# A change to a kernel

A Trainium2 kernel in raw Bass. Each change is traced through the code before it is run; then its result is given, and at the end why.

## The inputs

From the reference program:

~~~python
kernel_name = 'mk_adj_resnorm_d2_adj_512_52d435'
~~~

The reference program's inputs, by name, type and shape:

~~~text
x: float32 [128, 128, 512]
adj: int32 [128, 128, 128]
L0_gnn_W1: float32 [512, 1024]
L0_gnn_att_src1: float32 [4, 256]
L0_gnn_att_dst1: float32 [4, 256]
L0_gnn_b1: float32 [1024]
L0_gnn_W2: float32 [1024, 512]
L0_gnn_att_src2: float32 [1, 512]
L0_gnn_att_dst2: float32 [1, 512]
L0_gnn_b2: float32 [512]
L1_gnn_W: float32 [512, 512]
L1_gnn_a: float32 [1024, 1]
~~~

## The kernel

This version passes the check below. Parts that the changes do not touch are left out, as marked.

~~~python
from contextlib import ExitStack
import concourse.bass as bass
from concourse import mybir
F32 = mybir.dt.float32
F32R = mybir.dt.float32r
BF16 = mybir.dt.bfloat16
I32 = mybir.dt.int32
ALU = mybir.AluOpType
ACT = mybir.ActivationFunctionType
AX = mybir.AxisListType
P = 128
MASKED = -9e15
SLOPE = 0.2
EPS = 1e-5
def resnorm_gat_kernel(nc, x, x_t, adj_t, w1, a_src1, a_dst1, b1, w2, a_src2, a_dst2, b2, w3, a3, out):
    B, N, D = x.shape
    H, F = a_src1.shape
    HF = H * F
    assert N == P and D % P == 0 and F == 256 and D == 512
    KT1, KT2, KT3 = D // P, HF // P, D // P
    C1 = HF + 2 * H
    C1P = C1 // 3
# ... lines 23 to 26 left out
    LOOP_FROM, LOOP_TO, STEPS = 6, B - 4, B + 4
    with ExitStack() as ctx:
        def sb(name, shape, dt=F32):
            return ctx.enter_context(nc.sbuf_tensor(name, shape, dt))
        def sem(name):
            return ctx.enter_context(nc.semaphore(name))
        ident = sb("ident", [P, P])
        not_eye = sb("not_eye", [P, P], BF16)
        w1_hi, w1_lo = sb("w1_hi", [P, KT1, C1], F32R), sb("w1_lo", [P, KT1, C1], F32R)
        w2_hi, w2_lo = sb("w2_hi", [P, KT2, C2], F32R), sb("w2_lo", [P, KT2, C2], F32R)
        w3_hi, w3_lo = sb("w3_hi", [P, KT3, C2], F32R), sb("w3_lo", [P, KT3, C2], F32R)
        b1_rows = sb("b1_rows", [P, C1])
# ... lines 39 to 45 left out
        mask0, mask1 = sb("mask0", [P, 2, N], BF16), sb("mask1", [P, 2, N], BF16)
        mask_t = sb("mask_t", [P, N], BF16)
        att1, att2, att3 = sb("att1", [P, 2 * H]), sb("att2", [P, 2]), sb("att3", [P, 2])
        xl = sb("xl", [P, C1])
        xl_hi, xl_lo = sb("xl_hi", [P, HF], F32R), sb("xl_lo", [P, HF], F32R)
        z1, e1, p1 = sb("z1", [P, H * N]), sb("e1", [P, H * N]), sb("p1", [P, H, N])
        p1_hi, p1_lo = sb("p1_hi", [P, H, N], F32R), sb("p1_lo", [P, H, N], F32R)
        nmax1 = sb("nmax1", [P, H])
        den1, rden1 = sb("den1", [P, H]), sb("rden1", [P, H])
        p1_n = sb("p1_n", [P, H, N])
        neg, ex, h = sb("neg", [P, HF]), sb("ex", [P, HF]), sb("h", [P, HF])
        ht_hi, ht_lo = sb("ht_hi", [P, HF], F32R), sb("ht_lo", [P, HF], F32R)
        x2 = sb("x2", [P, C2])
        x2_hi, x2_lo = sb("x2_hi", [P, C2], F32R), sb("x2_lo", [P, C2], F32R)
# ... lines 60 to 62 left out
        den2, rden2 = sb("den2", [P, 1]), sb("rden2", [P, 1])
        y2, x1 = sb("y2", [P, D]), sb("x1", [P, 2, D])
# ... lines 65 to 67 left out
        z3, e3, p3 = sb("z3", [P, N]), sb("e3", [P, N]), sb("p3", [P, N])
        p3_hi, p3_lo = sb("p3_hi", [P, N], F32R), sb("p3_lo", [P, N], F32R)
        nmax3 = sb("nmax3", [P, 1])
        den3, rden3 = sb("den3", [P, 1]), sb("rden3", [P, 1])
        relu3, x1_relu3, y3 = sb("relu3", [P, D]), sb("x1_relu3", [P, D]), sb("y3", [P, D])
        res = sb("res", [P, 2, D])
        ln2, ln3 = sb("ln2", [P, 16]), sb("ln3", [P, 16])
        wide = ctx.enter_context(nc.psum_tensor("wide", [P, 3, 512], F32))
        pair = ctx.enter_context(nc.psum_tensor("pair", [P, 2, 512], F32))
        heads = ctx.enter_context(nc.psum_tensor("heads", [P, 2, 512], F32))
        score = ctx.enter_context(nc.psum_tensor("score", [P, 512], F32))
        vectors1_in, vectors2_in, vectors3_in, bias_in = map(
            sem, ("vectors1_in", "vectors2_in", "vectors3_in", "bias_in"))
        raw_in = [sem(f"raw_in_{u}") for u in range(KT1 + KT2 // 2 + KT3 // 2)]
        xt_in, x_in_s, adj_in, res_out = (
# ... lines 83 to 85 left out
        wa_hi_made, wa_lo_made = sem("wa_hi_made"), sem("wa_lo_made")
        (xt_hi_s, xt_lo_s, x_b2_s, mask_t_s, mask0_s, mask1_s) = map(
            sem, ("xt_hi_s", "xt_lo_s", "x_b2_s", "mask_t_s", "mask0_s", "mask1_s"))
        (xw1_s, bcast1_s, pt1_s, av1_s, ht_s) = map(sem, ("xw1_s", "bcast1_s", "pt1_s", "av1_s", "ht_s"))
        (hw2_s, bcast2_s, pt2_s, av2_s, x1t_s) = map(sem, ("hw2_s", "bcast2_s", "pt2_s", "av2_s", "x1t_s"))
        (xw3_s, bcast3_s, av3_s) = map(sem, ("xw3_s", "bcast3_s", "av3_s"))
        (att1_s, xl_s, xl_hi_s, xl_lo_s) = map(sem, ("att1_s", "xl_s", "xl_hi_s", "xl_lo_s"))
        (nmax1_s, z1_s, e1_s, p1_s, rden1_s, p1_hi_s, p1_lo_s) = map(
            sem, ("nmax1_s", "z1_s", "e1_s", "p1_s", "rden1_s", "p1_hi_s", "p1_lo_s"))
        (p1_n_s, neg_s, ex_s, h_s, ht_hi_s, ht_lo_s) = map(sem, ("p1_n_s", "neg_s", "ex_s", "h_s", "ht_hi_s", "ht_lo_s"))
        x2_s, wh_s = sem("x2_s"), sem("wh_s")
        (att2_s, x2_hi_s, x2_lo_s, nmax2_s, z2_s, e2_s, p2_s, rden2_s, p2_hi_s, p2_lo_s) = map(
            sem, ("att2_s", "x2_hi_s", "x2_lo_s", "nmax2_s", "z2_s", "e2_s", "p2_s",
                  "rden2_s", "p2_hi_s", "p2_lo_s"))
        (y2_s, bn2_s, mv2_s, ve2_s, lnv2_s, guess2_s, step2_s, factor2_s, rstd2_s, x1_s, x1_hi_s, x1_lo_s) = map(
            sem, ("y2_s", "bn2_s", "mv2_s", "ve2_s", "lnv2_s", "guess2_s", "step2_s", "factor2_s", "rstd2_s",
                  "x1_s", "x1_hi_s", "x1_lo_s"))
        (att3_s, wh_hi_s, wh_lo_s, nmax3_s, z3_s, e3_s, p3_s, rden3_s, p3_hi_s, p3_lo_s) = map(
            sem, ("att3_s", "wh_hi_s", "wh_lo_s", "nmax3_s", "z3_s", "e3_s", "p3_s",
                  "rden3_s", "p3_hi_s", "p3_lo_s"))
        (relu3_s, x1_relu3_s, y3_s, bn3_s, mv3_s, ve3_s, lnv3_s, guess3_s, step3_s, factor3_s, rstd3_s, res_s) = map(
            sem, ("relu3_s", "x1_relu3_s", "y3_s", "bn3_s", "mv3_s", "ve3_s", "lnv3_s", "guess3_s", "step3_s",
                  "factor3_s", "rstd3_s", "res_s"))
        def live(g):
            return not isinstance(g, int) or 0 <= g < B
        def is_step(i, n):
            return isinstance(i, int) and i == n
        def wait(eng, s, g, per=1, short=0):
            if not isinstance(g, int) or g >= 0:
                eng.wait_ge(s, g * per + (per - short))
# ... lines 116 to 118 left out
        def run(eng, step):
            for i in range(LOOP_FROM):
                step(i, i % 2)
            with eng.Fori(LOOP_FROM, LOOP_TO, 2) as i:
                step(i, 0)
                step(i + 1, 1)
            for i in range(LOOP_TO, STEPS):
                step(i, i % 2)
        a1_rows = (h, neg)
        a2_rows, a3_rows = res, x1
        scratch = (y3, relu3, x1_relu3)
        vectors1 = [(r[:, k * F:(k + 1) * F], k * F, F) for r in a1_rows for k in range(H)]
# ... lines 131 to 153 left out
            def rows(v, n):
                return v.unsqueeze(0).broadcast_to([P, n])
# ... lines 156 to 176 left out
            def step(i, c):
                load_x(i, c)
                load_xt(i + 2, c)
                load_adj(i + 1, 1 - c)
                if is_step(i, 0):
                    load_part(PARTS3[1])
                g = i - 4
                if live(g):
                    wait(sp, res_s, g)
                    sp.dma_start(out[g], res[:, c, :]).then_inc(res_out[c], 16)
# ... lines 187 to 206 left out
        def _(pe):
# ... lines 208 to 216 left out
            def xw1(g, c, kts):
                if not live(g):
                    return
                if kts[0] == 0:
                    if isinstance(g, int) and g == 0:
                        wait_weight(pe, PARTS1)
                    wait(pe, xt_hi_s, g)
                    wait(pe, xt_lo_s, g)
                    wait(pe, wh_s, g - 3)
                    wait(pe, p2_lo_s, g - 2)
                for k in kts:
                    mm = split_matmul(
                        [wide[:, ch, 0:C1P] for ch in range(3)], k, KT1,
                        (xt_hi[:, c, k * P:(k + 1) * P], xt_lo[:, c, k * P:(k + 1) * P]),
                        (lambda ch: w1_hi[:, k, ch * C1P:(ch + 1) * C1P],
                         lambda ch: w1_lo[:, k, ch * C1P:(ch + 1) * C1P]))
                if kts[-1] == KT1 - 1:
                    mm.then_inc(xw1_s, 1)
            def hw2(g, kts):
                if not live(g):
                    return
                if kts[0] == 0:
                    if isinstance(g, int) and g == 0:
                        wait_weight(pe, PARTS2)
                    wait(pe, y2_s, g - 1)
                    wait(pe, z3_s, g - 2)
                for k in kts:
                    if k in (0, KT2 // 2):
                        half = 1 if k == 0 else 0
                        wait(pe, ht_hi_s, g, 2, half)
                        wait(pe, ht_lo_s, g, 2, half)
                    mm = split_matmul(
                        [pair[:, ch, 0:C2P] for ch in range(2)], k, KT2,
                        (ht_hi[:, k * P:(k + 1) * P], ht_lo[:, k * P:(k + 1) * P]),
                        (lambda ch: w2_hi[:, k, ch * C2P:(ch + 1) * C2P],
                         lambda ch: w2_lo[:, k, ch * C2P:(ch + 1) * C2P]))
                if kts[-1] == KT2 - 1:
                    mm.then_inc(hw2_s, 1)
            def xw3(g, kts):
                if not live(g):
                    return
                if kts[0] == 0:
                    if isinstance(g, int) and g == 0:
                        wait_weight(pe, PARTS3)
                    wait(pe, x1_hi_s, g)
                    wait(pe, x1_lo_s, g)
                    if not isinstance(g, int) or g + 2 < B:
                        wait(pe, xl_s, g + 2)
                for k in kts:
                    mm = split_matmul(
                        [wide[:, ch, 0:C2P] for ch in range(2)], k, KT3,
                        (x1_hi[:, k * P:(k + 1) * P], x1_lo[:, k * P:(k + 1) * P]),
                        (lambda ch: w3_hi[:, k, ch * C2P:(ch + 1) * C2P],
                         lambda ch: w3_lo[:, k, ch * C2P:(ch + 1) * C2P]))
                if kts[-1] == KT3 - 1:
                    mm.then_inc(xw3_s, 1)
# ... lines 273 to 287 left out
            def bcast3(g):
                if live(g):
                    wait(pe, att3_s, g)
                    spread(pair[:, 1, :], att3, 1, bcast3_s)
            def pt1(g):
                if live(g):
                    wait(pe, p1_n_s, g)
                    for k in range(H):
                        mm = pe.transpose(score[:, k * N:(k + 1) * N], p1_n[:, k, :], ident[:, :])
                    mm.then_inc(pt1_s, 1)
            def pt2(g):
                if live(g):
                    wait(pe, p2_s, g)
                    pe.transpose(wide[:, 2, 0:N], p2[:, :], ident[:, :]).then_inc(pt2_s, 1)
            def av1(g):
                if live(g):
                    wait(pe, p1_hi_s, g)
                    wait(pe, xl_hi_s, g)
                    wait(pe, xl_lo_s, g)
                    wait(pe, y3_s, g - 3)
                    for k in range(H):
                        for n, v in enumerate((xl_hi, xl_lo)):
                            pe.matmul(heads[:, k // 2, (k % 2) * F:(k % 2 + 1) * F], p1_hi[:, k, :],
                                      v[:, k * F:(k + 1) * F], start=(k % 2 == 0 and n == 0), stop=False,
                                      skip_group_check=True)
                    wait(pe, p1_lo_s, g)
                    for k in range(H):
                        mm = pe.matmul(heads[:, k // 2, (k % 2) * F:(k % 2 + 1) * F], p1_lo[:, k, :],
                                       xl_hi[:, k * F:(k + 1) * F], start=False, stop=(k % 2 == 1),
                                       skip_group_check=True)
                        if k % 2 == 1:
                            mm.then_inc(av1_s, 1)
            def ht(g):
                if live(g):
                    for half in range(2):
                        wait(pe, h_s, g, 2, 0)
                        for k in range(4):
                            f = half * 4 + k
                            mm = pe.transpose(heads[:, half, k * P:(k + 1) * P], h[:, f * P:(f + 1) * P],
                                              ident[:, :])
                        mm.then_inc(ht_s, 1)
            def av_wide(dst, p_hi, p_lo, v_hi, v_lo, done):
                for n, (a, b) in enumerate(((p_hi, v_hi), (p_hi, v_lo), (p_lo, v_hi))):
                    mm = pe.matmul(dst, a[:, :], b[:, 0:D], start=(n == 0), stop=(n == 2))
                mm.then_inc(done, 1)
            def av2(g):
                if live(g):
# ... lines 335 to 339 left out
            def x1t(g, c):
                if live(g):
                    wait(pe, x1_s, g)
                    if not isinstance(g, int) or g + 2 < B:
                        wait(pe, xl_s, g + 2)
                    for k in range(KT3):
                        mm = pe.transpose(wide[:, 2, k * P:(k + 1) * P], x1[:, c, k * P:(k + 1) * P],
                                          ident[:, :])
                    mm.then_inc(x1t_s, 1)
            def av3(g):
                if live(g):
                    wait(pe, p3_hi_s, g)
                    wait(pe, p3_lo_s, g)
                    wait(pe, wh_hi_s, g)
                    wait(pe, wh_lo_s, g)
                    if not isinstance(g, int) or g + 2 < B:
                        wait(pe, ht_lo_s, g + 2, 2)
                    av_wide(heads[:, 0, :], p3_hi, p3_lo, wh_hi, wh_lo, av3_s)
            def step(i, c):
                xw1(i, c, [0])
                bcast3(i - 3)
                xw1(i, c, [1])
                ht(i - 1)
                xw1(i, c, [2, 3])
                hw2(i - 1, [0, 1])
                bcast1(i)
                av3(i - 3)
                hw2(i - 1, [2])
                x1t(i - 2, c)
                hw2(i - 1, [3, 4, 5, 6, 7])
                xw3(i - 2, [0])
                bcast2(i - 1)
                xw3(i - 2, [1])
                pt1(i)
                xw3(i - 2, [2, 3])
                pt2(i - 1)
                av1(i)
                av2(i - 1)
            run(pe, step)
        @block.scalar
        def _(act):
# ... lines 381 to 414 left out
            def x1_halves(g):
                if live(g):
                    wait(act, x1t_s, g)
                    wait(act, xw3_s, g - 1)
                    act.activation(x1_hi[:, :], wide[:, 2, :], ACT.Copy).then_inc(x1_hi_s, 1)
            def ht_halves(g):
                if live(g):
                    for half in range(2):
                        wait(act, ht_s, g, 2, 1 - half)
                        wait(act, hw2_s, g - 1)
                        act.activation(ht_hi[:, half * 512:(half + 1) * 512], heads[:, half, :],
                                       ACT.Copy, bias=-1.0).then_inc(ht_hi_s, 1)
            def xt_halves(g, c):
                if live(g):
                    wait_dma(act, xt_in, g, c)
                    wait(act, xw1_s, g - 2)
                    act.activation(xt_hi[:, c, :], xt[:, c, :], ACT.Copy).then_inc(xt_hi_s, 1)
            def root_guess(g, ln, ve_s, lnv_s, guess_s):
                if live(g):
                    wait(act, ve_s, g)
                    act.activation(ln[:, 9:10], ln[:, 8:9], ACT.Ln).then_inc(lnv_s, 1)
                    wait(act, lnv_s, g)
                    act.activation(ln[:, 10:11], ln[:, 9:10], ACT.Exp, scale=-0.5).then_inc(guess_s, 1)
# ... lines 438 to 447 left out
            def exp1(g):
                if live(g):
                    wait(act, e1_s, g)
                    wait(act, nmax1_s, g)
                    wait(act, p1_n_s, g - 1)
                    wait(act, rden1_s, g - 1)
                    for k in range(H):
                        act.activation(p1[:, k, :], e1[:, k * N:(k + 1) * N], ACT.Exp, bias=nmax1[:, k:k + 1],
                                       accum_out=den1[:, k:k + 1]).then_inc(p1_s, 1)
            def p1_halves(g):
                if live(g):
                    wait(act, pt1_s, g)
                    wait(act, av1_s, g - 1, 2)
                    act.activation(p1_hi[:, :, :].rearrange("p a b -> p (a b)"), score[:, :],
                                   ACT.Copy).then_inc(p1_hi_s, 1)
            def x2_copy(g):
                if live(g):
                    wait(act, att2_s, g)
                    wait(act, x2_lo_s, g - 1)
                    wait(act, x2_hi_s, g - 1)
                    act.activation(x2[:, :].rearrange("p (a b) -> p a b", a=2), pair[:, :, 0:C2P],
                                   ACT.Copy).then_inc(x2_s, 1)
# ... lines 470 to 474 left out
            def exp2(g):
                if live(g):
# ... lines 477 to 480 left out
                    act.activation(p2[:, :], e2[:, :], ACT.Exp, bias=nmax2[:, 0:1],
                                   accum_out=den2[:, 0:1]).then_inc(p2_s, 1)
            def p2_halves(g):
                if live(g):
                    wait(act, pt2_s, g)
                    wait(act, av2_s, g - 1)
                    act.activation(p2_hi[:, :], wide[:, 2, 0:N], ACT.Copy).then_inc(p2_hi_s, 1)
            def elu_negative(g, b):
                if live(g):
                    wait(act, av1_s, g, 2, 1 - b)
                    wait(act, ex_s, g - 1, 2)
                    cols = slice(b * 512, (b + 1) * 512)
                    act.activation(neg[:, cols], heads[:, b, :], ACT.Relu, scale=-1.0).then_inc(neg_s, 1)
                    wait(act, neg_s, g, 2, 1 - b)
                    wait(act, h_s, g - 1, 2)
                    act.activation(ex[:, cols], neg[:, cols], ACT.Exp, scale=-1.0).then_inc(ex_s, 1)
            def step(i, c):
                wh_halves(i - 3)
                xt_halves(i + 1, 1 - c)
                ht_halves(i - 1)
                root_guess(i - 2, ln2, ve2_s, lnv2_s, guess2_s)
                exp3(i - 3)
                xl_halves(i)
                x1_halves(i - 2)
                relu_part3(i - 3)
                exp1(i)
                if is_step(i, 0):
                    attention_hi(PARTS2)
                x2_copy(i - 1)
                x2_halves(i - 1)
                p1_halves(i)
                exp2(i - 1)
                p2_halves(i - 1)
                wh_copy(i - 2)
                root_guess(i - 3, ln3, ve3_s, lnv3_s, guess3_s)
                elu_negative(i, 0)
                elu_negative(i, 1)
                if is_step(i, 0):
                    weight_hi(PARTS3[1:])
                if is_step(i, 1):
                    attention_hi(PARTS3)
# ... lines 522 to 528 left out
        def _(dve):
            def attention_columns(us, vectors_in):
                dve.wait_ge(vectors_in, 16 if vectors_in is vectors3_in else 2 * 16)
                for u in us:
                    (_, _cols, _hi, _lo, wa, vectors), kt, n, _src, raw, _before, q = parts[u]
                    dve.wait_ge(raw_in[u], 16)
                    for t in range(n):
                        for j, (vec, at, length) in enumerate(vectors):
                            if q >= len(scratch):
                                dve.wait_ge(product_made, q - len(scratch) + 1)
                            dve.tensor_tensor_reduce(scratch[q % len(scratch)][:, 0:length],
                                                     raw[:, t, at:at + length], vec, 1.0, 0.0, ALU.mult,
                                                     ALU.add, wa[:, kt + t, j:j + 1]).then_inc(product_made, 1)
                            q += 1
            def masked_scores(g, z, src, att, mask, mask_s, bc_s, e_s, z_s, heads_of=1):
                if live(g):
                    wait(dve, bc_s, g)
                    wait(dve, mask_s, g)
                    wait(dve, e_s, g - 1)
                    for k in range(heads_of):
                        last = dve.scalar_tensor_tensor(
                            out=z[:, k * N:(k + 1) * N], in0=src[:, k * N:(k + 1) * N],
                            scalar=att[:, heads_of + k:heads_of + k + 1], in1=mask, op0=ALU.add, op1=ALU.add)
                    last.then_inc(z_s, 1)
            def negative_max(g, e, nmax, e_s, nmax_s, p_s, per):
                if live(g):
                    wait(dve, e_s, g)
                    wait(dve, p_s, g - 1, per)
                    dve.tensor_reduce(nmax, e, AX.X, ALU.max, negate=True).then_inc(nmax_s, 1)
            def leaky(g, z, e, z_s, e_s, p_s, per):
                if live(g):
                    wait(dve, z_s, g)
                    wait(dve, p_s, g - 1, per)
                    dve.scalar_tensor_tensor(out=e, in0=z, scalar=SLOPE, in1=z,
                                             op0=ALU.mult, op1=ALU.max).then_inc(e_s, 1)
# ... lines 564 to 566 left out
            def make_mask1(g, c):
                if live(g):
                    wait(dve, z3_s, g - 2)
                    mask_of(mask1[:, c, :], g, c, mask1_s)
            def make_mask_t(g, c):
                if live(g):
                    wait(dve, mask0_s, g - 1)
                    mask_of(mask_t[:, :], g, c, mask_t_s)
            def att_wh(g):
                if live(g):
                    wait(dve, xw3_s, g)
                    dve.tensor_copy(att3[:, :], wide[:, 1, S2:S2 + 2]).then_inc(att3_s, 1)
            def elu(g, b):
                if live(g):
                    wait(dve, ex_s, g, 2, 1 - b)
                    wait(dve, ht_s, g - 1, 2)
                    cols = slice(b * 512, (b + 1) * 512)
                    dve.scalar_tensor_tensor(out=h[:, cols], in0=heads[:, b, :], scalar=0.0, in1=ex[:, cols],
                                             op0=ALU.max, op1=ALU.add).then_inc(h_s, 1)
            def residual2(g, c):
                if live(g):
                    wait(dve, av2_s, g)
                    wait(dve, x_b2_s, g)
                    dve.scalar_tensor_tensor(out=y2[:, :], in0=pair[:, 0, :], scalar=rden2[:, 0:1],
                                             in1=x_b2[:, c, :], op0=ALU.mult, op1=ALU.add).then_inc(y2_s, 1)
            def statistics(g, ln, y, y_s, bn_s):
                if live(g):
                    wait(dve, y_s, g)
                    dve.bn_stats(ln[:, 0:6], y[:, :]).then_inc(bn_s, 1)
            def mean_variance(g, ln, bn_s, mv_s):
                if live(g):
                    dve.wait_ge(bias_in, 2 * 16)
                    wait(dve, bn_s, g)
                    dve.bn_aggr(ln[:, 6:8], ln[:, 0:6]).then_inc(mv_s, 1)
            def add_eps(g, ln, mv_s, ve_s):
                if live(g):
                    wait(dve, mv_s, g)
                    dve.tensor_scalar(ln[:, 8:9], ln[:, 7:8], EPS, None, ALU.add).then_inc(ve_s, 1)
            def newton_step(g, ln, guess_s, step_s):
                if live(g):
                    wait(dve, guess_s, g)
                    dve.scalar_tensor_tensor(out=ln[:, 11:12], in0=ln[:, 10:11], scalar=ln[:, 10:11],
                                             in1=ln[:, 8:9], op0=ALU.mult, op1=ALU.mult).then_inc(step_s, 1)
            def newton_factor(g, ln, step_s, factor_s):
                if live(g):
                    wait(dve, step_s, g)
                    dve.tensor_scalar(ln[:, 12:13], ln[:, 11:12], -0.5, 1.5, ALU.mult,
                                      ALU.add).then_inc(factor_s, 1)
            def newton_root(g, ln, factor_s, rstd_s):
                if live(g):
                    wait(dve, factor_s, g)
                    dve.tensor_tensor(ln[:, 13:14], ln[:, 12:13], ln[:, 10:11], ALU.mult).then_inc(rstd_s, 1)
            def normalise2(g, c):
                if live(g):
                    wait(dve, rstd2_s, g)
                    wait(dve, x1_relu3_s, g - 2)
                    dve.tensor_scalar(x1[:, c, :], y2[:, :], ln2[:, 6:7], ln2[:, 13:14],
                                      ALU.subtract, ALU.mult).then_inc(x1_s, 1)
            def denominator(g, den, rden, p_s, per, used_s, rden_s):
                if live(g):
                    wait(dve, p_s, g, per)
                    wait(dve, used_s, g - 1)
                    dve.reciprocal(rden[:, :], den[:, :]).then_inc(rden_s, 1)
            def p3_rest(g):
                if live(g):
                    wait(dve, p3_hi_s, g)
                    wait(dve, av3_s, g - 1)
                    dve.scalar_tensor_tensor(out=p3_lo[:, :], in0=p3[:, :], scalar=rden3[:, 0:1], in1=p3_hi[:, :],
                                             op0=ALU.mult, op1=ALU.subtract).then_inc(p3_lo_s, 1)
# ... lines 636 to 640 left out
            def ht_rest(g, halves):
                if live(g):
                    for half in halves:
                        cols = slice(half * 512, (half + 1) * 512)
                        wait(dve, ht_hi_s, g, 2, 1 - half)
                        wait(dve, hw2_s, g - 1)
                        dve.scalar_tensor_tensor(out=ht_lo[:, cols], in0=heads[:, half, :], scalar=-1.0,
                                                 in1=ht_hi[:, cols], op0=ALU.add, op1=ALU.subtract).then_inc(ht_lo_s, 1)
            def residual3(g):
                if live(g):
                    wait(dve, x1_relu3_s, g)
                    dve.scalar_tensor_tensor(out=y3[:, :], in0=heads[:, 0, :], scalar=SLOPE, in1=x1_relu3[:, :],
                                             op0=ALU.mult, op1=ALU.add).then_inc(y3_s, 1)
            def normalise3(g, c):
                if live(g):
                    wait(dve, rstd3_s, g)
                    wait_dma(dve, res_out, g - 2, c)
                    dve.tensor_scalar(res[:, c, :], y3[:, :], ln3[:, 6:7], ln3[:, 13:14],
                                      ALU.subtract, ALU.mult).then_inc(res_s, 1)
            def att_xl(g):
                if live(g):
                    wait(dve, xw1_s, g)
                    wait(dve, bcast1_s, g - 1)
                    wait(dve, z1_s, g - 1)
                    dve.tensor_copy(att1[:, :], wide[:, 2, S1:S1 + 2 * H]).then_inc(att1_s, 1)
            def bias_xl(g):
                if live(g):
                    wait(dve, xl_hi_s, g - 1)
                    wait(dve, xl_lo_s, g - 1)
                    dve.tensor_tensor(xl[:, :].rearrange("p (a b) -> p a b", a=3), wide[:, :, 0:C1P],
                                      b1_rows[:, :].rearrange("p (a b) -> p a b", a=3),
                                      ALU.add).then_inc(xl_s, 1)
            def att_h(g):
                if live(g):
                    wait(dve, hw2_s, g)
                    dve.tensor_copy(att2[:, :], pair[:, 1, S2:S2 + 2]).then_inc(att2_s, 1)
            def p1_rest(g):
                if live(g):
                    wait(dve, p1_hi_s, g)
                    wait(dve, av1_s, g - 1, 2)
                    dve.tensor_tensor(p1_lo[:, :, :].rearrange("p a b -> p (a b)"), score[:, :],
                                      p1_hi[:, :, :].rearrange("p a b -> p (a b)"),
                                      ALU.subtract).then_inc(p1_lo_s, 1)
            def p2_rest(g):
                if live(g):
                    wait(dve, p2_hi_s, g)
                    wait(dve, av2_s, g - 1)
                    dve.tensor_tensor(p2_lo[:, :], wide[:, 2, 0:N], p2_hi[:, :], ALU.subtract).then_inc(p2_lo_s, 1)
            def step(i, c):
                elu(i - 1, 0)
                newton_step(i - 4, ln3, guess3_s, step3_s)
                newton_factor(i - 4, ln3, step3_s, factor3_s)
                elu(i - 1, 1)
                newton_root(i - 4, ln3, factor3_s, rstd3_s)
                residual2(i - 2, c)
                normalise3(i - 4, c)
                statistics(i - 2, ln2, y2, y2_s, bn2_s)
                mean_variance(i - 2, ln2, bn2_s, mv2_s)
                ht_rest(i - 1, [0])
                add_eps(i - 2, ln2, mv2_s, ve2_s)
                masked_scores(i - 3, z3, pair[:, 1, 0:N], att3, mask1[:, 1 - c, :], mask1_s, bcast3_s, e3_s, z3_s)
                make_mask1(i - 1, 1 - c)
                newton_step(i - 2, ln2, guess2_s, step2_s)
                leaky(i - 3, z3[:, :], e3[:, :], z3_s, e3_s, p3_s, 1)
                newton_factor(i - 2, ln2, step2_s, factor2_s)
                negative_max(i - 3, e3[:, :], nmax3[:, :], e3_s, nmax3_s, p3_s, 1)
                ht_rest(i - 1, [1])
                if is_step(i, 1):
                    attention_columns(PARTS3[1:], vectors3_in)
                att_xl(i)
                denominator(i - 3, den3, rden3, p3_s, 1, p3_lo_s, rden3_s)
                newton_root(i - 2, ln2, factor2_s, rstd2_s)
                p3_rest(i - 3)
                bias_xl(i)
                normalise2(i - 2, c)
                masked_scores(i, z1, score, att1, mask0[:, c, :], mask0_s, bcast1_s, e1_s, z1_s, H)
                make_mask_t(i + 1, 1 - c)
                leaky(i, z1[:, :], e1[:, :], z1_s, e1_s, p1_s, H)
                negative_max(i, e1[:, :].rearrange("p (k s) -> p k s", k=H), nmax1[:, :], e1_s, nmax1_s, p1_s, H)
                if is_step(i, 0):
                    attention_columns(PARTS2[3:], vectors2_in)
                x1_rest(i - 2)
                denominator(i, den1, rden1, p1_s, H, p1_n_s, rden1_s)
                att_h(i - 1)
                residual3(i - 3)
                masked_scores(i - 1, z2, wide[:, 2, 0:N], att2, mask0[:, 1 - c, :], mask0_s, bcast2_s, e2_s, z2_s)
                leaky(i - 1, z2[:, :], e2[:, :], z2_s, e2_s, p2_s, 1)
                negative_max(i - 1, e2[:, :], nmax2[:, :], e2_s, nmax2_s, p2_s, 1)
                statistics(i - 3, ln3, y3, y3_s, bn3_s)
                p1_rest(i)
                mean_variance(i - 3, ln3, bn3_s, mv3_s)
                denominator(i - 1, den2, rden2, p2_s, 1, y2_s, rden2_s)
                add_eps(i - 3, ln3, mv3_s, ve3_s)
                att_wh(i - 2)
                p2_rest(i - 1)
                if is_step(i, 0):
                    attention_columns(PARTS3[:1], vectors3_in)
            dve.memset(b1_rows[:, HF:C1], 0.0).then_inc(pads_made, 1)
            dve.memset(wa2[:, :, 2:4], 0.0).then_inc(pads_made, 1)
            dve.memset(wa3[:, :, 2:4], 0.0).then_inc(pads_made, 1)
# ... lines 741 to 746 left out
        @block.gpsimd
        def _(pool):
            pool.memset(ident[:, :], 0.0).then_inc(ident_zero, 1)
            pool.wait_ge(ident_zero, 1)
            pool.affine_select(out=ident[:, :], in_=ident[:, :], compare_op=ALU.not_equal, fill=1.0, base=0,
                               pattern=[[-1, P]], channel_multiplier=1).then_inc(ident_made, 1)
            pool.wait_ge(ident_made, 1)
            pool.tensor_scalar(not_eye[:, :], ident[:, :], -1.0, 1.0, ALU.mult, ALU.add).then_inc(consts_made, 1)
            def weight_lo(us):
                for u in us:
# ... lines 757 to 800 left out
            def normalise_p1(g):
                if live(g):
                    wait(pool, rden1_s, g)
                    wait(pool, pt1_s, g - 1)
                    pool.tensor_tensor(p1_n[:, :, :], p1[:, :, :], rden1[:, :].unsqueeze(2).broadcast_to([P, H, N]),
                                       ALU.mult).then_inc(p1_n_s, 1)
            def step(i, c):
                wh_rest(i - 3)
                xt_rest(i + 1, 1 - c)
                residual_bias(i - 1, 1 - c)
                xl_rest(i)
                residual_relu(i - 3, 1 - c)
                normalise_p1(i)
                x2_rest(i - 1)
                make_mask0(i + 1, 1 - c)
                if is_step(i, 0):
                    attention_lo(PARTS2)
                    weight_lo(PARTS3)
                if is_step(i, 1):
                    attention_lo(PARTS3)
# ... lines 821 to 828 left out
def kernel(x, adj, L0_gnn_W1, L0_gnn_att_src1, L0_gnn_att_dst1, L0_gnn_b1, L0_gnn_W2, L0_gnn_att_src2,
# ... lines 830 to 834 left out
    B, N, D = x.shape
# ... lines 836 to 845 left out
    for name, a in given.items():
        a = np.ascontiguousarray(a)
        arrays[f"in_{name}"] = a
        args[name] = nc.dram_tensor(f"in_{name}", a.shape, mybir.dt.from_np(a.dtype), kind="ExternalInput").ap()
    args["out"] = nc.dram_tensor("out", (B, N, D), F32, kind="ExternalOutput").ap()
# ... lines 851 to 854 left out
~~~

## The check

Each version is built for the chip and then run in the instruction-level simulator with its race detector on. The run must end, and the outputs must be finite and agree with the reference within bounds. A version can fail by a data race, a semaphore race, a deadlock, NaN or inf, wrong values, a read of memory that it has not written, or a refusal by the build. The simulator fills memory that was never written with NaN and refuses most reads of bytes that still belong to an earlier tile. The race detector takes semaphore waits and drains, with what follows from them, as order. Queue order serves between TensorE's matmuls and transposes, except in the row-tile case below; on another engine it does not order a compute instruction's write after an earlier compute instruction's read, whatever the distance. It also counts as data races, when nothing orders them, two engines on one PSUM bank and 32-partition quadrant, reads included; two matmuls from different row tiles of one tiling mode into one bank and quadrant; and two Pool instructions in which different Q7 cores both read or both write the same 16 partitions, the cores being counted from each operand's start partition. A wait on an engine's compute instruction covers its earlier compute instructions. Most reads of SBUF or PSUM bytes last written under another tensor's name are refused, padding included.

## Change 1, to the kernel above

~~~diff
--- before.py
+++ after.py
@@ -32,6 +32,7 @@
             return ctx.enter_context(nc.semaphore(name))
         ident = sb("ident", [P, P])
         not_eye = sb("not_eye", [P, P], BF16)
+        minus_one = sb("minus_one", [P, 1])
         w1_hi, w1_lo = sb("w1_hi", [P, KT1, C1], F32R), sb("w1_lo", [P, KT1, C1], F32R)
         w2_hi, w2_lo = sb("w2_hi", [P, KT2, C2], F32R), sb("w2_lo", [P, KT2, C2], F32R)
         w3_hi, w3_lo = sb("w3_hi", [P, KT3, C2], F32R), sb("w3_lo", [P, KT3, C2], F32R)
@@ -49,11 +50,12 @@
         xl = sb("xl", [P, C1])
         xl_hi, xl_lo = sb("xl_hi", [P, HF], F32R), sb("xl_lo", [P, HF], F32R)
         z1, e1, p1 = sb("z1", [P, H * N]), sb("e1", [P, H * N]), sb("p1", [P, H, N])
-        p1_hi, p1_lo = sb("p1_hi", [P, H, N], F32R), sb("p1_lo", [P, H, N], F32R)
+        p1_split = sb("p1_split", [P, H, 2, N], F32R)
         nmax1 = sb("nmax1", [P, H])
         den1, rden1 = sb("den1", [P, H]), sb("rden1", [P, H])
         p1_n = sb("p1_n", [P, H, N])
-        neg, ex, h = sb("neg", [P, HF]), sb("ex", [P, HF]), sb("h", [P, HF])
+        o_hi = sb("o_hi", [P, HF // P, N])
+        o1, ex, h = sb("o1", [P, HF]), sb("ex", [P, HF]), sb("h", [P, HF])
         ht_hi, ht_lo = sb("ht_hi", [P, HF], F32R), sb("ht_lo", [P, HF], F32R)
         x2 = sb("x2", [P, C2])
         x2_hi, x2_lo = sb("x2_hi", [P, C2], F32R), sb("x2_lo", [P, C2], F32R)
@@ -76,6 +78,7 @@
         pair = ctx.enter_context(nc.psum_tensor("pair", [P, 2, 512], F32))
         heads = ctx.enter_context(nc.psum_tensor("heads", [P, 2, 512], F32))
         score = ctx.enter_context(nc.psum_tensor("score", [P, 512], F32))
+        heads_parts = heads[:, :, :].rearrange("p b (t a n) -> p (b t) a n", a=2, n=N)
         vectors1_in, vectors2_in, vectors3_in, bias_in = map(
             sem, ("vectors1_in", "vectors2_in", "vectors3_in", "bias_in"))
         raw_in = [sem(f"raw_in_{u}") for u in range(KT1 + KT2 // 2 + KT3 // 2)]
@@ -86,13 +89,13 @@
         wa_hi_made, wa_lo_made = sem("wa_hi_made"), sem("wa_lo_made")
         (xt_hi_s, xt_lo_s, x_b2_s, mask_t_s, mask0_s, mask1_s) = map(
             sem, ("xt_hi_s", "xt_lo_s", "x_b2_s", "mask_t_s", "mask0_s", "mask1_s"))
-        (xw1_s, bcast1_s, pt1_s, av1_s, ht_s) = map(sem, ("xw1_s", "bcast1_s", "pt1_s", "av1_s", "ht_s"))
+        (xw1_s, bcast1_s, pt1_s, av1_s) = map(sem, ("xw1_s", "bcast1_s", "pt1_s", "av1_s"))
         (hw2_s, bcast2_s, pt2_s, av2_s, x1t_s) = map(sem, ("hw2_s", "bcast2_s", "pt2_s", "av2_s", "x1t_s"))
         (xw3_s, bcast3_s, av3_s) = map(sem, ("xw3_s", "bcast3_s", "av3_s"))
         (att1_s, xl_s, xl_hi_s, xl_lo_s) = map(sem, ("att1_s", "xl_s", "xl_hi_s", "xl_lo_s"))
         (nmax1_s, z1_s, e1_s, p1_s, rden1_s, p1_hi_s, p1_lo_s) = map(
             sem, ("nmax1_s", "z1_s", "e1_s", "p1_s", "rden1_s", "p1_hi_s", "p1_lo_s"))
-        (p1_n_s, neg_s, ex_s, h_s, ht_hi_s, ht_lo_s) = map(sem, ("p1_n_s", "neg_s", "ex_s", "h_s", "ht_hi_s", "ht_lo_s"))
+        (p1_n_s, o_hi_s, o1_s, ex_s, h_s, ht_hi_s, ht_lo_s) = map(sem, ("p1_n_s", "o_hi_s", "o1_s", "ex_s", "h_s", "ht_hi_s", "ht_lo_s"))
         x2_s, wh_s = sem("x2_s"), sem("wh_s")
         (att2_s, x2_hi_s, x2_lo_s, nmax2_s, z2_s, e2_s, p2_s, rden2_s, p2_hi_s, p2_lo_s) = map(
             sem, ("att2_s", "x2_hi_s", "x2_lo_s", "nmax2_s", "z2_s", "e2_s", "p2_s",
@@ -124,7 +127,7 @@
                 step(i + 1, 1)
             for i in range(LOOP_TO, STEPS):
                 step(i, i % 2)
-        a1_rows = (h, neg)
+        a1_rows = (h, o1)
         a2_rows, a3_rows = res, x1
         scratch = (y3, relu3, x1_relu3)
         vectors1 = [(r[:, k * F:(k + 1) * F], k * F, F) for r in a1_rows for k in range(H)]
@@ -299,33 +302,25 @@
                 if live(g):
                     wait(pe, p2_s, g)
                     pe.transpose(wide[:, 2, 0:N], p2[:, :], ident[:, :]).then_inc(pt2_s, 1)
-            def av1(g):
-                if live(g):
-                    wait(pe, p1_hi_s, g)
-                    wait(pe, xl_hi_s, g)
-                    wait(pe, xl_lo_s, g)
-                    wait(pe, y3_s, g - 3)
-                    for k in range(H):
+            def av1(g, half):
+                if live(g):
+                    if half == 0:
+                        wait(pe, p1_hi_s, g)
+                        wait(pe, p1_lo_s, g)
+                        wait(pe, xl_hi_s, g)
+                        wait(pe, xl_lo_s, g)
+                        wait(pe, y3_s, g - 3)
+                    else:
+                        wait(pe, o1_s, g, 2, 1)
+                    for t in range(4):
+                        f = half * 4 + t
                         for n, v in enumerate((xl_hi, xl_lo)):
-                            pe.matmul(heads[:, k // 2, (k % 2) * F:(k % 2 + 1) * F], p1_hi[:, k, :],
-                                      v[:, k * F:(k + 1) * F], start=(k % 2 == 0 and n == 0), stop=False,
-                                      skip_group_check=True)
-                    wait(pe, p1_lo_s, g)
-                    for k in range(H):
-                        mm = pe.matmul(heads[:, k // 2, (k % 2) * F:(k % 2 + 1) * F], p1_lo[:, k, :],
-                                       xl_hi[:, k * F:(k + 1) * F], start=False, stop=(k % 2 == 1),
-                                       skip_group_check=True)
-                        if k % 2 == 1:
-                            mm.then_inc(av1_s, 1)
-            def ht(g):
-                if live(g):
-                    for half in range(2):
-                        wait(pe, h_s, g, 2, 0)
-                        for k in range(4):
-                            f = half * 4 + k
-                            mm = pe.transpose(heads[:, half, k * P:(k + 1) * P], h[:, f * P:(f + 1) * P],
-                                              ident[:, :])
-                        mm.then_inc(ht_s, 1)
+                            mm = pe.matmul(heads[:, t // 2, (t % 2) * 2 * N:(t % 2 + 1) * 2 * N],
+                                           v[:, f * P:(f + 1) * P],
+                                           p1_split[:, f * P // F].rearrange("p a b -> p (a b)"),
+                                           start=(t % 2 == 0 and n == 0), stop=(t % 2 == 1 and n == 1),
+                                           skip_group_check=True)
+                    mm.then_inc(av1_s, 1)
             def av_wide(dst, p_hi, p_lo, v_hi, v_lo, done):
                 for n, (a, b) in enumerate(((p_hi, v_hi), (p_hi, v_lo), (p_lo, v_hi))):
                     mm = pe.matmul(dst, a[:, :], b[:, 0:D], start=(n == 0), stop=(n == 2))
@@ -353,27 +348,27 @@
                     wait(pe, wh_hi_s, g)
                     wait(pe, wh_lo_s, g)
                     if not isinstance(g, int) or g + 2 < B:
-                        wait(pe, ht_lo_s, g + 2, 2)
+                        wait(pe, o1_s, g + 2, 2)
                     av_wide(heads[:, 0, :], p3_hi, p3_lo, wh_hi, wh_lo, av3_s)
             def step(i, c):
                 xw1(i, c, [0])
+                av1(i - 1, 1)
                 bcast3(i - 3)
-                xw1(i, c, [1])
-                ht(i - 1)
-                xw1(i, c, [2, 3])
-                hw2(i - 1, [0, 1])
+                xw1(i, c, [1, 2, 3])
+                hw2(i - 1, [0])
                 bcast1(i)
+                hw2(i - 1, [1, 2, 3, 4])
+                x1t(i - 2, c)
+                hw2(i - 1, [5])
                 av3(i - 3)
-                hw2(i - 1, [2])
-                x1t(i - 2, c)
-                hw2(i - 1, [3, 4, 5, 6, 7])
+                hw2(i - 1, [6, 7])
                 xw3(i - 2, [0])
                 bcast2(i - 1)
                 xw3(i - 2, [1])
                 pt1(i)
                 xw3(i - 2, [2, 3])
                 pt2(i - 1)
-                av1(i)
+                av1(i, 0)
                 av2(i - 1)
             run(pe, step)
         @block.scalar
@@ -420,9 +415,10 @@
             def ht_halves(g):
                 if live(g):
                     for half in range(2):
-                        wait(act, ht_s, g, 2, 1 - half)
+                        cols = slice(half * 512, (half + 1) * 512)
+                        wait(act, h_s, g, 2, 1 - half)
                         wait(act, hw2_s, g - 1)
-                        act.activation(ht_hi[:, half * 512:(half + 1) * 512], heads[:, half, :],
+                        act.activation(ht_hi[:, cols], h[:, cols],
                                        ACT.Copy, bias=-1.0).then_inc(ht_hi_s, 1)
             def xt_halves(g, c):
                 if live(g):
@@ -458,7 +454,7 @@
                 if live(g):
                     wait(act, pt1_s, g)
                     wait(act, av1_s, g - 1, 2)
-                    act.activation(p1_hi[:, :, :].rearrange("p a b -> p (a b)"), score[:, :],
+                    act.activation(p1_split[:, :, 0, :], score[:, :].rearrange("p (k s) -> p k s", k=H),
                                    ACT.Copy).then_inc(p1_hi_s, 1)
             def x2_copy(g):
                 if live(g):
@@ -485,25 +481,28 @@
                     wait(act, pt2_s, g)
                     wait(act, av2_s, g - 1)
                     act.activation(p2_hi[:, :], wide[:, 2, 0:N], ACT.Copy).then_inc(p2_hi_s, 1)
-            def elu_negative(g, b):
-                if live(g):
-                    wait(act, av1_s, g, 2, 1 - b)
-                    wait(act, ex_s, g - 1, 2)
-                    cols = slice(b * 512, (b + 1) * 512)
-                    act.activation(neg[:, cols], heads[:, b, :], ACT.Relu, scale=-1.0).then_inc(neg_s, 1)
-                    wait(act, neg_s, g, 2, 1 - b)
+            def heads_hi(g, half):
+                if live(g):
+                    wait(act, av1_s, g, 2, 1 - half)
+                    wait(act, o1_s, g - 1, 2)
+                    act.activation(o_hi[:, half * 4:half * 4 + 4, :], heads_parts[:, :, 0, :], ACT.Copy,
+                                   bias=1.0).then_inc(o_hi_s, 1)
+            def elu_exp(g, half):
+                if live(g):
+                    cols = slice(half * 512, (half + 1) * 512)
+                    wait(act, o1_s, g, 2, 1 - half)
                     wait(act, h_s, g - 1, 2)
-                    act.activation(ex[:, cols], neg[:, cols], ACT.Exp, scale=-1.0).then_inc(ex_s, 1)
+                    act.activation(ex[:, cols], o1[:, cols], ACT.Exp, bias=minus_one[:, 0:1]).then_inc(ex_s, 1)
             def step(i, c):
                 wh_halves(i - 3)
                 xt_halves(i + 1, 1 - c)
+                root_guess(i - 2, ln2, ve2_s, lnv2_s, guess2_s)
                 ht_halves(i - 1)
-                root_guess(i - 2, ln2, ve2_s, lnv2_s, guess2_s)
                 exp3(i - 3)
                 xl_halves(i)
                 x1_halves(i - 2)
+                exp1(i)
                 relu_part3(i - 3)
-                exp1(i)
                 if is_step(i, 0):
                     attention_hi(PARTS2)
                 x2_copy(i - 1)
@@ -512,9 +511,11 @@
                 exp2(i - 1)
                 p2_halves(i - 1)
                 wh_copy(i - 2)
+                heads_hi(i, 0)
+                elu_exp(i, 0)
+                heads_hi(i, 1)
+                elu_exp(i, 1)
                 root_guess(i - 3, ln3, ve3_s, lnv3_s, guess3_s)
-                elu_negative(i, 0)
-                elu_negative(i, 1)
                 if is_step(i, 0):
                     weight_hi(PARTS3[1:])
                 if is_step(i, 1):
@@ -576,17 +577,27 @@
                 if live(g):
                     wait(dve, xw3_s, g)
                     dve.tensor_copy(att3[:, :], wide[:, 1, S2:S2 + 2]).then_inc(att3_s, 1)
-            def elu(g, b):
-                if live(g):
-                    wait(dve, ex_s, g, 2, 1 - b)
-                    wait(dve, ht_s, g - 1, 2)
-                    cols = slice(b * 512, (b + 1) * 512)
-                    dve.scalar_tensor_tensor(out=h[:, cols], in0=heads[:, b, :], scalar=0.0, in1=ex[:, cols],
-                                             op0=ALU.max, op1=ALU.add).then_inc(h_s, 1)
+            def sum_heads(g, half):
+                if live(g):
+                    wait(dve, o_hi_s, g, 2, 1 - half)
+                    wait(dve, ex_s, g - 1, 2)
+                    wait(dve, h_s, g - 1, 2)
+                    dve.tensor_tensor(o1[:, half * 512:(half + 1) * 512].rearrange("p (t n) -> p t n", n=N),
+                                      heads_parts[:, :, 1, :], o_hi[:, half * 4:half * 4 + 4, :],
+                                      ALU.add).then_inc(o1_s, 1)
+            def elu(g, half):
+                if live(g):
+                    wait(dve, ex_s, g, 2, 1 - half)
+                    wait(dve, ht_hi_s, g - 1, 2)
+                    wait(dve, ht_lo_s, g - 1, 2)
+                    cols = slice(half * 512, (half + 1) * 512)
+                    dve.scalar_tensor_tensor(out=h[:, cols], in0=ex[:, cols], scalar=1.0, in1=o1[:, cols],
+                                             op0=ALU.min, op1=ALU.max).then_inc(h_s, 1)
             def residual2(g, c):
                 if live(g):
                     wait(dve, av2_s, g)
                     wait(dve, x_b2_s, g)
+                    wait(dve, rden2_s, g)
                     dve.scalar_tensor_tensor(out=y2[:, :], in0=pair[:, 0, :], scalar=rden2[:, 0:1],
                                              in1=x_b2[:, c, :], op0=ALU.mult, op1=ALU.add).then_inc(y2_s, 1)
             def statistics(g, ln, y, y_s, bn_s):
@@ -644,7 +655,7 @@
                         cols = slice(half * 512, (half + 1) * 512)
                         wait(dve, ht_hi_s, g, 2, 1 - half)
                         wait(dve, hw2_s, g - 1)
-                        dve.scalar_tensor_tensor(out=ht_lo[:, cols], in0=heads[:, half, :], scalar=-1.0,
+                        dve.scalar_tensor_tensor(out=ht_lo[:, cols], in0=h[:, cols], scalar=-1.0,
                                                  in1=ht_hi[:, cols], op0=ALU.add, op1=ALU.subtract).then_inc(ht_lo_s, 1)
             def residual3(g):
                 if live(g):
@@ -678,61 +689,62 @@
                 if live(g):
                     wait(dve, p1_hi_s, g)
                     wait(dve, av1_s, g - 1, 2)
-                    dve.tensor_tensor(p1_lo[:, :, :].rearrange("p a b -> p (a b)"), score[:, :],
-                                      p1_hi[:, :, :].rearrange("p a b -> p (a b)"),
-                                      ALU.subtract).then_inc(p1_lo_s, 1)
+                    dve.tensor_tensor(p1_split[:, :, 1, :], score[:, :].rearrange("p (k s) -> p k s", k=H),
+                                      p1_split[:, :, 0, :], ALU.subtract).then_inc(p1_lo_s, 1)
             def p2_rest(g):
                 if live(g):
                     wait(dve, p2_hi_s, g)
                     wait(dve, av2_s, g - 1)
                     dve.tensor_tensor(p2_lo[:, :], wide[:, 2, 0:N], p2_hi[:, :], ALU.subtract).then_inc(p2_lo_s, 1)
             def step(i, c):
+                sum_heads(i - 1, 0)
+                residual2(i - 2, c)
                 elu(i - 1, 0)
+                sum_heads(i - 1, 1)
+                statistics(i - 2, ln2, y2, y2_s, bn2_s)
+                elu(i - 1, 1)
                 newton_step(i - 4, ln3, guess3_s, step3_s)
+                mean_variance(i - 2, ln2, bn2_s, mv2_s)
                 newton_factor(i - 4, ln3, step3_s, factor3_s)
-                elu(i - 1, 1)
-                newton_root(i - 4, ln3, factor3_s, rstd3_s)
-                residual2(i - 2, c)
-                normalise3(i - 4, c)
-                statistics(i - 2, ln2, y2, y2_s, bn2_s)
-                mean_variance(i - 2, ln2, bn2_s, mv2_s)
-                ht_rest(i - 1, [0])
                 add_eps(i - 2, ln2, mv2_s, ve2_s)
                 masked_scores(i - 3, z3, pair[:, 1, 0:N], att3, mask1[:, 1 - c, :], mask1_s, bcast3_s, e3_s, z3_s)
+                newton_root(i - 4, ln3, factor3_s, rstd3_s)
                 make_mask1(i - 1, 1 - c)
+                leaky(i - 3, z3[:, :], e3[:, :], z3_s, e3_s, p3_s, 1)
+                normalise3(i - 4, c)
+                negative_max(i - 3, e3[:, :], nmax3[:, :], e3_s, nmax3_s, p3_s, 1)
                 newton_step(i - 2, ln2, guess2_s, step2_s)
-                leaky(i - 3, z3[:, :], e3[:, :], z3_s, e3_s, p3_s, 1)
+                ht_rest(i - 1, [0])
                 newton_factor(i - 2, ln2, step2_s, factor2_s)
-                negative_max(i - 3, e3[:, :], nmax3[:, :], e3_s, nmax3_s, p3_s, 1)
                 ht_rest(i - 1, [1])
+                newton_root(i - 2, ln2, factor2_s, rstd2_s)
+                denominator(i - 3, den3, rden3, p3_s, 1, p3_lo_s, rden3_s)
+                att_xl(i)
+                bias_xl(i)
+                masked_scores(i, z1, score, att1, mask0[:, c, :], mask0_s, bcast1_s, e1_s, z1_s, H)
+                p3_rest(i - 3)
+                normalise2(i - 2, c)
+                leaky(i, z1[:, :], e1[:, :], z1_s, e1_s, p1_s, H)
+                negative_max(i, e1[:, :].rearrange("p (k s) -> p k s", k=H), nmax1[:, :], e1_s, nmax1_s, p1_s, H)
+                make_mask_t(i + 1, 1 - c)
                 if is_step(i, 1):
                     attention_columns(PARTS3[1:], vectors3_in)
-                att_xl(i)
-                denominator(i - 3, den3, rden3, p3_s, 1, p3_lo_s, rden3_s)
-                newton_root(i - 2, ln2, factor2_s, rstd2_s)
-                p3_rest(i - 3)
-                bias_xl(i)
-                normalise2(i - 2, c)
-                masked_scores(i, z1, score, att1, mask0[:, c, :], mask0_s, bcast1_s, e1_s, z1_s, H)
-                make_mask_t(i + 1, 1 - c)
-                leaky(i, z1[:, :], e1[:, :], z1_s, e1_s, p1_s, H)
-                negative_max(i, e1[:, :].rearrange("p (k s) -> p k s", k=H), nmax1[:, :], e1_s, nmax1_s, p1_s, H)
                 if is_step(i, 0):
                     attention_columns(PARTS2[3:], vectors2_in)
                 x1_rest(i - 2)
                 denominator(i, den1, rden1, p1_s, H, p1_n_s, rden1_s)
                 att_h(i - 1)
-                residual3(i - 3)
                 masked_scores(i - 1, z2, wide[:, 2, 0:N], att2, mask0[:, 1 - c, :], mask0_s, bcast2_s, e2_s, z2_s)
                 leaky(i - 1, z2[:, :], e2[:, :], z2_s, e2_s, p2_s, 1)
                 negative_max(i - 1, e2[:, :], nmax2[:, :], e2_s, nmax2_s, p2_s, 1)
-                statistics(i - 3, ln3, y3, y3_s, bn3_s)
+                residual3(i - 3)
                 p1_rest(i)
-                mean_variance(i - 3, ln3, bn3_s, mv3_s)
-                denominator(i - 1, den2, rden2, p2_s, 1, y2_s, rden2_s)
-                add_eps(i - 3, ln3, mv3_s, ve3_s)
                 att_wh(i - 2)
                 p2_rest(i - 1)
+                denominator(i - 1, den2, rden2, p2_s, 1, y2_s, rden2_s)
+                statistics(i - 3, ln3, y3, y3_s, bn3_s)
+                mean_variance(i - 3, ln3, bn3_s, mv3_s)
+                add_eps(i - 3, ln3, mv3_s, ve3_s)
                 if is_step(i, 0):
                     attention_columns(PARTS3[:1], vectors3_in)
             dve.memset(b1_rows[:, HF:C1], 0.0).then_inc(pads_made, 1)
@@ -747,6 +759,7 @@
         @block.gpsimd
         def _(pool):
             pool.memset(ident[:, :], 0.0).then_inc(ident_zero, 1)
+            pool.memset(minus_one[:, :], -1.0)
             pool.wait_ge(ident_zero, 1)
             pool.affine_select(out=ident[:, :], in_=ident[:, :], compare_op=ALU.not_equal, fill=1.0, base=0,
                                pattern=[[-1, P]], channel_multiplier=1).then_inc(ident_made, 1)
@@ -809,8 +822,8 @@
                 xt_rest(i + 1, 1 - c)
                 residual_bias(i - 1, 1 - c)
                 xl_rest(i)
+                normalise_p1(i)
                 residual_relu(i - 3, 1 - c)
-                normalise_p1(i)
                 x2_rest(i - 1)
                 make_mask0(i + 1, 1 - c)
                 if is_step(i, 0):
~~~

### Trace

**Step 1. Inventory, in diff order.**
- New `minus_one` [P,1]. `p1_hi`/`p1_lo` become `p1_split` [P,H,2,N]. New `o_hi` [P,8,N]. `neg` becomes `o1`.
- `heads_parts` is a view of `heads` (2 banks). `ht_s` and `neg_s` go; `o_hi_s` and `o1_s` come. `a1_rows` uses `o1`.
- PE: `av1(g, half)` produces transposed heads, `ht` is removed, `av3` waits `o1_s`, and the step is reordered.
- ACT: `ht_halves` reads `h`; `p1_halves` writes `p1_split`; `heads_hi` and `elu_exp` are new; the step is reordered.
- DVE: `sum_heads` is new, `elu`, `ht_rest` and `p1_rest` are rewritten, `residual2` gains `rden2_s`, and the step is reordered.
- Pool: memset of `minus_one` without an increment; `normalise_p1` goes before `residual_relu`.

**Step 2. Shapes and arithmetic.** H=4, HF=1024, f=0..7, and `f * P // F` gives heads 0,0,1,1,2,2,3,3. The stationary operand is `v[:, f*P:(f+1)*P]` (source × feature); the moving operand is 256 columns, hi then lo. Output: feature × (hi|lo) at `heads[:, t//2, (t%2)*256:...]`, one bank per matmul. `heads_parts` has strides 512 and 256, which merge into four blocks of 256; slices are [P,4,128], matching `o_hi[:, half*4:half*4+4, :]`. `o_hi` = hi+1 and `o1` = o+1. Then max(min(exp(o),1), o+1) is o+1 for positive o and exp(o) for negative o, which is elu+1. `ht_halves` and `ht_rest` subtract 1. `h` is already feature-major, so `hw2` gets what it got from the transposes. A large positive o is now exponentiated too; fp32 overflow needs o above about 88, and nothing printed points there.

**Step 3. Accumulation bits.** For each bank, t even, n=0 has start. t odd, n=0 has no start: do stale bits make it add? The Trainium skill's PSUM page says the first-matmul flag clears the whole 2 KiB bank on the quadrants written, so columns 256..511 are overwritten and n=1 then adds. The order t even then t odd suits this. `xw1`'s open groups are in `wide` and `hw2`'s in `pair`, so no start cuts them. `x1t` and `bcast2` use `wide` bank 2 when only `xw3`'s banks 0 and 1 could be open.

**Step 4. `minus_one`.** Who orders `pool.memset(minus_one[:, :], -1.0)` before ACT's read? `elu_exp(0,0)` waits `o1_s`≥1, from `sum_heads`, which waits `o_hi_s`≥1, then `av1_s`, then `p1_hi_s`, then `pt1_s`, then PE's `wait(pe, p1_n_s, g)`. `p1_n_s` is incremented by a later Pool instruction, and a wait on it covers the memset. Ordered.

**Step 5. `heads` banks.** `av1(g,1)` overwrites both banks after `wait(pe, o1_s, g, 2, 1)` = 2g+1; that sum waited `o_hi_s`≥2g+1, so both readers of half 0 are done. `av1(g,0)` overwrites half 1 of g-1. No `o1_s` wait is printed there. At g=1, `p1_lo_s`≥2 comes from DVE step 1, after `sum_heads(0,1)`; the same holds at any g, and that sum waited ACT's read. Bank 0's `av3(g-3)` result is guarded by `y3_s`. `av3(g)` waits `o1_s` at 2(g+3). For g=B-2 that wait is dropped, but `p3_lo_s` of that step covers `residual3(B-3)` and all sums. The ACT and DVE reads of one half are ordered by `o_hi_s`.

**Step 6. New SBUF buffers across iterations.**
- `p1_split`: both writers wait `av1_s`≥2g, after `av1(g-1,1)`; one increment per half gives two per g.
- `xl_hi`/`xl_lo` are now read by `av1(g-1,1)` in step g. `xl_halves` and `xl_rest` are left out. A rewrite that uses new `xl` follows `xl_s`(g), from `bias_xl`, after `sum_heads(g-1,1)`, which followed `av1_s`≥2g.
- `o_hi`: `wait(act, o1_s, g - 1, 2)`. `o1`: waits on `ex_s` and `h_s`. `ex`: `h_s`. `h`: `ht_hi_s` and `ht_lo_s`.
- `ht_hi`: `hw2_s` for PE; DVE's old read through `h_s`(g), whose `elu` waited `ht_lo_s`.
- Read after write on DVE: `elu` reads `o1` through `ex_s`, itself after `o1_s`; `ht_rest` reads `h` through `ht_hi_s`, after `h_s`.
- Prologue reads of `o1` as attention rows precede `sum_heads(0,0)` because the PE chain waited `p1_lo_s`, a later DVE instruction.

**Step 7. Removed and moved waits on DVE.** `denominator(i-1)` for `rden2` now follows `p2_rest`, so `av2_s` no longer covers it; `wait(dve, rden2_s, g)` does. `y2` rewriting follows `av2_s`, itself after `p2_lo_s`, after `normalise2` of the step before. `y3`: `residual3(g)` waits `x1_relu3_s`, whose input `av3` waited `p3_lo_s`, after `normalise3(g-1)` in the same step. `ln2`/`ln3` columns: each writer waits its predecessor's increment in the chain, which is after the old reader. `att3`: `xw3_s` follows `x1_lo_s`, after the `z3` read.

**Step 8. Deadlock, middle trip i.** ACT at the end of step i-1 holds at `elu_exp(i-1,0)` for DVE's first instruction of step i, which needs `o_hi_s` and, already met, `ex_s` and `h_s` of i-2. `heads_hi(i-1,1)` needs `av1(i-1,1)`, behind `xw1(i,[0])`; that needs `xt_hi_s`, `xt_lo_s`, `wh_s`(i-3) and `p2_lo_s`(i-2), all from step i-1 before the hold. `residual2(i-2)` needs `av2(i-2)`, last in PE step i-1. `newton_step(i-4)` comes after `elu(i-1,1)`, and its `root_guess` after `elu_exp(i-1,1)`.
`bcast1(i)` sits behind `hw2(i-1,[0])`, needing `ht_lo_s` half 0, `y2_s` and `z3_s`, all earlier in DVE than `masked_scores(i, z1)`. `x1t` needs `normalise2`, which follows bcast1's consumer. `exp1(i)` before `relu_part3` needs neither `av3` nor the relu. `residual_relu` after `normalise_p1` needs `rden1_s`, issued before `residual3`. No cycle.

**Step 9. First trips and last.** Step 0's `weight_hi(PARTS3[1:])` now waits for DVE and PE of step 1 up to `sum_heads(0,1)`; these need Pool's `xt_rest(1)`, ahead of `weight_lo(PARTS3)`. `attention_hi(PARTS3)` after `elu_exp(1,1)` needs PE's `av1(1,1)` in step 2, ahead of `xw3(0)`. `make_mask_t(2)` now precedes `attention_columns(PARTS3[1:])` and needs `load_adj(2)`, behind `load_part(PARTS3[1])`; that load's waits are left out, but it cannot need its own product. For i≥B the `live` tests drop both halves together.

**Step 10. Operands and space.** Copy with immediate bias, Exp with a [P,1] SBUF bias, and one PSUM tensor input per DVE instruction are all legal; VectorE inputs start at partition 0. Space grows by 4096 bytes for `o_hi` plus `minus_one`; `p1_split` equals the two buffers it replaces. Some declarations are left out, so the total cannot be formed.

**Step 11. Weighing.** No fault was found. The riskiest access is `av1(g,0)` overwriting banks read by `sum_heads(g-1,1)`; `wait(pe, p1_lo_s, g)` closes it. What remains is the unseen space total and unseen helper waits. The forecast is a pass.

Verdict before the run: it passes the check (chance of passing: 80 in 100).

### Result

The version passed the check.

## Why change 1 passed

A near version was refused by the build:

~~~text
AssertionError: scalar_tensor_tensor: in0 and in1 cannot both be in PSUM; an instruction reads at most one non-scalar input from PSUM (copy one to SBUF first)
  line 749, in _: run(dve, step)
  line 122, in run: step(i, i % 2)
  line 691, in step: sum_heads(i - 1, 0)
  line 576, in sum_heads: dve.scalar_tensor_tensor(
~~~

From that version to this one (the hunks that bear on the fault; 2 others are left out):

~~~diff
--- before.py
+++ after.py
@@ -55,4 +55,5 @@
         den1, rden1 = sb("den1", [P, H]), sb("rden1", [P, H])
         p1_n = sb("p1_n", [P, H, N])
+        o_hi = sb("o_hi", [P, HF // P, N])
         o1, ex, h = sb("o1", [P, HF]), sb("ex", [P, HF]), sb("h", [P, HF])
         ht_hi, ht_lo = sb("ht_hi", [P, HF], F32R), sb("ht_lo", [P, HF], F32R)
@@ -78,4 +79,5 @@
         heads = ctx.enter_context(nc.psum_tensor("heads", [P, 2, 512], F32))
         score = ctx.enter_context(nc.psum_tensor("score", [P, 512], F32))
+        heads_parts = heads[:, :, :].rearrange("p b (t a n) -> p (b t) a n", a=2, n=N)
         vectors1_in, vectors2_in, vectors3_in, bias_in = map(
             sem, ("vectors1_in", "vectors2_in", "vectors3_in", "bias_in"))
@@ -480,4 +482,10 @@
                     wait(act, av2_s, g - 1)
                     act.activation(p2_hi[:, :], wide[:, 2, 0:N], ACT.Copy).then_inc(p2_hi_s, 1)
+            def heads_hi(g, half):
+                if live(g):
+                    wait(act, av1_s, g, 2, 1 - half)
+                    wait(act, o1_s, g - 1, 2)
+                    act.activation(o_hi[:, half * 4:half * 4 + 4, :], heads_parts[:, :, 0, :], ACT.Copy,
+                                   bias=1.0).then_inc(o_hi_s, 1)
             def elu_exp(g, half):
                 if live(g):
@@ -504,5 +512,7 @@
                 p2_halves(i - 1)
                 wh_copy(i - 2)
+                heads_hi(i, 0)
                 elu_exp(i, 0)
+                heads_hi(i, 1)
                 elu_exp(i, 1)
                 root_guess(i - 3, ln3, ve3_s, lnv3_s, guess3_s)
@@ -570,12 +580,10 @@
             def sum_heads(g, half):
                 if live(g):
-                    wait(dve, av1_s, g, 2, 1 - half)
+                    wait(dve, o_hi_s, g, 2, 1 - half)
                     wait(dve, ex_s, g - 1, 2)
                     wait(dve, h_s, g - 1, 2)
-                    parts_of_p = heads[:, :, :].rearrange("p b (t a n) -> p (b t) a n", a=2, n=N)
-                    dve.scalar_tensor_tensor(
-                        out=o1[:, half * 512:(half + 1) * 512].rearrange("p (t n) -> p t n", n=N),
-                        in0=parts_of_p[:, :, 0, :], scalar=1.0, in1=parts_of_p[:, :, 1, :],
-                        op0=ALU.add, op1=ALU.add).then_inc(o1_s, 1)
+                    dve.tensor_tensor(o1[:, half * 512:(half + 1) * 512].rearrange("p (t n) -> p t n", n=N),
+                                      heads_parts[:, :, 1, :], o_hi[:, half * 4:half * 4 + 4, :],
+                                      ALU.add).then_inc(o1_s, 1)
             def elu(g, half):
                 if live(g):
~~~

The place where this rewrite could most easily have broken is the sum of the hi and lo halves of `heads`, both of which sit in PSUM. The near version summed them in one `scalar_tensor_tensor` with `in0=parts_of_p[:, :, 0, :]` and `in1=parts_of_p[:, :, 1, :]`. The build refused it: "in0 and in1 cannot both be in PSUM". The PSUM page gives the chip side: a VectorE instruction takes at most one tensor input from PSUM, and given two it reads the second as zeros and reports no error.

In this version `heads_hi` copies the hi half to SBUF with `bias=1.0`. `sum_heads` then adds `heads_parts[:, :, 1, :]` from PSUM to `o_hi[:, half * 4:half * 4 + 4, :]` from SBUF.

The copy brings a second reader of the two banks. `wait(dve, o_hi_s, g, 2, 1 - half)` puts DVE's read after ACT's. In `av1`, `wait(pe, o1_s, g, 2, 1)` holds back the second half's matmuls until both reads are done. For the next graph's first half, `wait(pe, p1_lo_s, g)` covers them, because `p1_rest` comes after both `sum_heads` calls of that step. `wait(act, o1_s, g - 1, 2)` guards the reuse of `o_hi`.

The trace in hindsight. The forecast was right. Step 10 names the deciding rule, "one PSUM tensor input per DVE instruction", and step 5 closes the bank reuse that the copy brings. Step 5's counts hold: the wait in `av1(g,1)` is for 2g+1, and the one in `av3(g)` for 2(g+3).

The pass settles the doubt about total space: the build accepted it. It also shows no deadlock. `elu` takes the minimum of `ex` and 1.0, so an infinity there would not reach `h`. Step 6 on the rewriting of `xl_hi` and `xl_lo`, step 9 on the first loads, and parts of steps 7 and 8 rested on left-out helpers. The trace gave the two-PSUM-input rule one clause and ranked the bank overwrite as the riskiest access.

To carry over. When a change makes VectorE combine two matmul results, check that only one tensor input is in PSUM; if one half is first copied out by another engine, check that the next matmul into those banks is ordered after both reads.
